# A change to a kernel

A Trainium2 kernel in raw Bass. Each change is traced through the code before it is run; then its result is given, and at the end why.

## The inputs

From the reference program:

~~~python
kernel_name = 'mk_gnn_resnorm_d2_gnn_r32_619fd0'
~~~

The reference program's inputs, by name, type and shape:

~~~text
x: float32 [3125, 128]
src: int32 [100000]
dst: int32 [100000]
edge_weight: float32 [100000]
L0_gnn_Wm: float32 [257, 128]
L0_gnn_bm: float32 [128]
L0_gnn_W1: float32 [256, 128]
L0_gnn_b1: float32 [128]
L0_gnn_W2: float32 [128, 128]
L0_gnn_b2: float32 [128]
L1_gnn_W1l: float32 [256, 128]
L1_gnn_b1l: float32 [256]
L1_gnn_W1r: float32 [256, 128]
L1_gnn_W2l: float32 [128, 256]
L1_gnn_b2l: float32 [128]
L1_gnn_W2r: float32 [128, 256]
~~~

## The kernel

This version passes the check below. Parts that the changes do not touch are left out, as marked.

~~~python
import concourse.bass as bass
from concourse import mybir
from contextlib import ExitStack
P = 128
N = 3125
F = 128
HID2 = 256
E = 100000
NT = -(-N // P)
LASTN = N - (NT - 1) * P
SB = 256
NS = -(-E // SB)
# ... lines 13 to 17 left out
W = 13
COLS = NT * W
AW = N + W
AWORDS = NT * AW // 2
# ... lines 22 to 33 left out
NBL = -(-N // 512)
LATE = NT - 3
ROWS = 4
STEP = -(-P // ROWS)
# ... lines 38 to 44 stand in the diff
    return LASTN if t == NT - 1 else P
def last_group(t):
    return min(NG - 1, 8 * t + 9)
def turn(t):
# ... lines 49 to 51 left out
def columns(j):
    return CHUNKS[j][0] * P, min(CHUNKS[j][1] * P, N)
def parts_of(j):
    t0, t1 = CHUNKS[j]
    whole = min(t1, NT - 1) - t0
    return [(t0, whole, P)] + ([(NT - 1, 1, LASTN)] if t1 == NT else [])
def plan():
# ... lines 59 to 68 left out
    for n, q in enumerate((4, 0, 1, 2, 3)):
# ... lines 70 to 73 left out
PIECES = plan()
LOADS = [c for c, p in enumerate(PIECES) if p[4]]
DRAIN = ((NG + 3, 0, 6), (NG + 4, 6, 10), (NG + 6, 10, 14), (NG + 8, 14, 18), (NG + 9, 18, LATE))
def landings(g):
    return sum(4 - (i in OWN) for i in range(g % GR, g + 1, GR))
def supers(g):
    return range(2 * g, min(2 * g + 2, NS))
# ... lines 81 to 87 stand in the diff
    zs_d = dram("zs_d", [NT * P, F])
    x1_d = dram("x1_d", [NT * P, F])
    r_d = dram("r_d", [NT * P, F])
    g_d = dram("g_d", [NT * P, F])
# ... lines 92 to 99 left out
    with ctx:
        def sb(name, shape, dt=f32):
            return ctx.enter_context(nc.sbuf_tensor(name, shape, dt))
        def sem(name):
            return ctx.enter_context(nc.semaphore(name))
        def carve(base, *shapes):
            at, views = 0, []
            for dt, *dims in shapes:
                words = 1
                for d in dims:
                    words *= d
                words = -(-words // 2) if dt in (bf16, f16) else words
                v = base[:, at:at + words]
                v = v if dt == f32 else v.bitcast(dt)
                n = 1
                for d in dims:
                    n *= d
                v = v[:, 0:n]
                if len(dims) == 2:
                    v = v.rearrange("p (a b) -> p a b", b=dims[1])
                if len(dims) == 3:
                    v = v.rearrange("p (a b c) -> p a b c", b=dims[1], c=dims[2])
                if len(dims) == 4:
                    v = v.rearrange("p (a b c d) -> p a b c d", b=dims[1], c=dims[2], d=dims[3])
                at += words
                views.append(v)
            assert at <= base.shape[1], (at, base.shape)
            return views
        ident = sb("ident", [P, P])
        ones_b = sb("ones_b", [P, P], bf16)
        one_r = sb("one_r", [1, 1])
        eps = sb("eps", [P, 1])
        scale_c = sb("scale_c", [P, NT])
        large = sb("large", [P, 1], i32)
# ... lines 134 to 137 left out
        w1r = sb("w1r", [P, HID2])
# ... lines 139 to 144 left out
        adj = adj_w[:, :].bitcast(bf16).rearrange("p (h n) -> p h n", n=AW)
        (xin, xT, zs_s, dst_i, src_i, w_s, dst_f, src_f, hi_i, hi_f, lo_f, rel, key_f, ends_f, key3_f, key2_f, res,
         wp_s, mask_s, io_i, num_i, num_f, dn_i, dn_f, bad, over, wd, wdT, ww_row, ww_res, ww_p, none_s) = carve(
            adj_w,
            (f32, NT, F), (f32, NT * P), (f32, NT, F),
            (i32, BB, SB), (i32, BB, SB), (f32, BB, SB), (f32, BB, SB), (f32, BB, SB), (i32, BB, SB), (f32, BB, SB),
            (f32, BB, SB), (f32, BB, SB), (f32, BB, SB), (f32, BB, SB), (f32, BB, SB), (f32, BB, P), (f32, BB, SB),
            (bf16, 3, BB, SB), (bf16, BB, SB),
# ... lines 153 to 158 stand in the diff
            area,
            (f32, AW), (f32, F), (f32, P), (bf16, P), (f32, P), (f32, P), (bf16, 3, F), (f32, 2, P), (f32, P), (bf16, WR, 512),
            (i32, 2, NS), (f32, 2, NS), (f32, 2, NS), (bf16, 2, 2 * NG), (bf16, NS + 1),
# ... lines 162 to 164 left out
            (f16, COLS + 1), (bf16, NT + 1), (bf16, W + 1), (bf16, 4, 3 * F), (f32, 1024))
# ... lines 166 to 168 left out
        ws = quad.rearrange("p a b -> p (a b)").bitcast(f32)[:, 0:F]
        def raw(g):
            return aggT[:, 512 * g:512 * g + 512] if g < 3 else raw_l[:, g - 3, :]
# ... lines 172 to 182 stand in the diff
        def part(h):
            return gparts[:, h, :] if h < 20 else late[:, h - 20, :]
        xr_last = gparts[:, NT - 1, :].bitcast(f32)[:, 0:F]
        def x_rows(t):
            return xr_last if t == NT - 1 else xr
# ... lines 188 to 194 stand in the diff
         q_end, q_e, q_x, q_xT, q_a, q_aT, q_h, q_y, q_o, q_r, q_wd, q_w1l, q_w2l, q_w2r, q_bm, q_b2l, q_one) = carve(
            adj_w,
            (i32, 2), (bf16, SB), (bf16, SB), (f32, SB), (f32, 2, F), (f32, SB), (f32, 1), (f32, 2, P), (i32, NT), (f32, NT),
            (i32, SB), (f32, SB), (f32, 2 * NT, SB), (f32, 2, NT), (f32, 2, NT), (f32, NT), (f32, NT),
            (i32, NT), (f32, F), (f32, F), (f32, P), (f32, F), (f32, P), (f32, 2, P), (f32, F), (f32, F), (f32, F),
            (f32, F), (f32, HID2), (f32, 2, F), (f32, 2, F), (f32, F), (f32, F), (f32, P))
        bank = [ctx.enter_context(nc.psum_tensor(f"bank{i}", [P, 512], f32)) for i in range(8)]
        T_BANK, S_BANK, L_BANK, A_BANK, M0, M1 = bank[0:2], bank[2], bank[3], bank[4:6], bank[6], bank[7]
        clean, consts, order = sem("clean"), sem("consts"), sem("order")
        l_x = [sem(f"l_x{i}") for i in range(4)]
        l_src, l_dst, l_w, l_next, l_starts, l_ws, l_par, l_ww = (
            sem(n) for n in ("l_src", "l_dst", "l_w", "l_next", "l_starts", "l_ws", "l_par", "l_ww"))
        src_f_ready, src_T, src_ready = sem("src_f_ready"), sem("src_T"), sem("src_ready")
        dst_f_ready, rows_ready = sem("dst_f_ready"), [sem(f"row_ready{i}") for i in range(4)]
        nat_T, nat_sb = sem("nat_T"), sem("nat_sb")
        w_high, w_rest, w_mid, w_ready0, w_ready = (sem(n) for n in ("w_high", "w_rest", "w_mid", "w_ready0", "w_ready"))
        ww_ready, ww_stored = sem("ww_ready"), sem("ww_stored")
        x_T, x_sb, zs_ps, zs_sb, zs_st = sem("x_T"), sem("x_sb"), sem("zs_ps"), sem("zs_sb"), sem("zs_st")
        wp_st0, wp_st, mask_ready, mask_st = sem("wp_st0"), sem("wp_st"), sem("mask_ready"), sem("mask_st")
        bad_ready, bad_ps, large_ready = sem("bad_ready"), sem("bad_ps"), sem("large_ready")
        wd_T, wd_sb, wc_ps, wc_sb = sem("wd_T"), sem("wd_sb"), sem("wc_ps"), sem("wc_sb")
        raw_ps, raw_sb = sem("raw_ps"), sem("raw_sb")
        l_own_r, l_own = sem("l_own_r"), [sem(f"l_own{i}") for i in range(2)]
        landed = [sem(f"landed{i}") for i in range(GR)]
        l_mask = [sem(f"l_mask{i}") for i in range(MR)]
        l_wp = [sem(f"l_wp{i}") for i in range(WR)]
        l_quad, piece_ps, acc_sb = [sem(f"l_quad{i}") for i in range(2)], sem("piece_ps"), sem("acc_sb")
        t_ps, scanned, sT_ps, st_sb = sem("t_ps"), sem("scanned"), sem("sT_ps"), sem("st_sb")
        made, picked, ae_ps, ae_sb = sem("made"), sem("picked"), sem("ae_ps"), sem("ae_sb")
        l_xr, xr_sb, deg_ps, scale_sb, scale_st = (
            sem(n) for n in ("l_xr", "xr_sb", "deg_ps", "scale_sb", "scale_st"))
        v_ps, hid_sb, o_ps, y_sb, var_sb, sd_sb = (sem(n) for n in ("v_ps", "hid_sb", "o_ps", "y_sb", "var_sb", "sd_sb"))
        x1_sb, x1_T, x1T_sb, zr_ps, zr_sb, parts_sb = (
            sem(n) for n in ("x1_sb", "x1_T", "x1T_sb", "zr_ps", "zr_sb", "parts_sb"))
        x1_st, zr_st = sem("x1_st"), sem("zr_st")
# ... lines 230 to 238 stand in the diff
        q_begin, q_noded, q_noted, q_in = sem("q_begin"), sem("q_noded"), sem("q_noted"), [sem(f"q_in{q}") for q in range(3)]
        q_counted, q_tile = sem("q_counted"), [sem(f"q_tile{q}") for q in range(3)]
        q_got = [sem(f"q_got{q}") for q in range(3)]
        q_ends = [sem(f"q_ends{q}") for q in range(3)]
        q_pe, q_act, q_dve = sem("q_pe"), sem("q_act"), sem("q_dve")
# ... lines 244 to 262 left out
            return table[t * P:(t + m) * P, :].rearrange("(t p) f -> p t f", p=P)
        def slots(k, off):
            return k - off if 0 <= k - off < NG else None
# ... lines 266 to 272 stand in the diff
            return [(c, *p) for c, p in enumerate(PIECES) if p[0] + off == k]
        def width(j):
            return min(512, N - 512 * j)
        def transfers(j):
            return sum(len(parts_of(i)) for i in range(j % 2, j + 1, 2))
        LAST = len(CHUNKS)
        @block.sync
        def _(sp):
# ... lines 281 to 285 left out
            for tile, table in ((wd[:, :], Wm[0:F, :]), (w1a[:, :], W1[0:F, :]), (w1b[:, :], W1[F:2 * F, :]), (w2[:, :], W2),
                                (w1r[:, :], W1rT), (bm_c, bm.rearrange("(p o) -> p o", o=1)),
                                (b1_c, b1.rearrange("(p o) -> p o", o=1)), (b1l_c[:, 0:1], b1l[0:P].rearrange("(p o) -> p o", o=1)),
                                (b1l_c[:, 1:2], b1l[P:HID2].rearrange("(p o) -> p o", o=1)),
# ... lines 290 to 339 left out
            def usual():
                def load_quad(n, stored):
                    _, _, h0, h1, _ = PIECES[LOADS[n]]
# ... lines 343 to 402 left out
                for i, (a, b) in enumerate(((0, 8), (8, 16), (16, 20))):
                    sp.dma_start(gparts[:, a:b, :], tiled(parts_d, a, b - a)).then_inc(l_parts[i], 16)
# ... lines 405 to 407 left out
                sp.dma_start(late[:, 0:NT - 22, :], tiled(parts_d, 20, NT - 22)).then_inc(l_parts[2], 16)
# ... lines 409 to 425 left out
                def load_zr(i):
                    j = ORDER[i]
                    if i:
                        sp.wait_ge(h1_pre, i)
# ... lines 430 to 439 left out
                def store_r(n):
                    t, m = PAIRS[n]
                    sp.wait_ge(r_sb, n + 1)
# ... lines 443 to 453 left out
                sp.dma_start(b2b[:, :], b2l.rearrange("(o f) -> o f", o=1).broadcast_to([P, F])).then_inc(l_b2, 16)
                for j in range(NBL + 1):
                    if j + 1 < NBL:
                        load_zr(j + 1)
                    if j + 2 < NBL:
                        load_scale(j + 2)
                    for n in pairs_of(j - 1):
                        store_r(n)
                        if n >= 1 and n + 3 < len(PAIRS):
                            load_x1(n + 3)
                for i in range(2):
                    sp.wait_ge(r_st[i], 16 * len(range(i, len(PAIRS), 2)))
                sp.wait_ge(h1_ps, NBL)
                def load_scales(j):
                    a, b = columns(j)
                    if j >= 2:
                        sp.wait_ge(scaled, j - 1)
                    sp.dma_start(scT[j % 2][:, 0:b - a], scale_d[0:1, a:b].broadcast_to([P, b - a])).then_inc(l_s2[j % 2], 16)
                def load_rx(j):
                    if j >= 2:
                        sp.wait_ge(added, j - 1)
                    for t, m, k in parts_of(j):
                        o = t - CHUNKS[j][0]
                        sp.dma_start(rx(j)[0:k, o:o + m, :], tiled(r_d, t, m) if k == P else r_d[t * P:N, :].unsqueeze(1)).then_inc(
                            l_rx[j % 2], 16)
                def store_out(j):
                    sp.wait_ge(out_sb, j + 1)
# ... lines 481 to 487 stand in the diff
                for j in range(LAST):
                    if j + 2 < LAST:
                        load_scales(j + 2)
                        load_rx(j + 2)
                    store_out(j)
                for i in range(2):
                    sp.wait_ge(out_st[i], 16 * transfers(LAST - 1 - (LAST - 1 - i) % 2))
# ... lines 495 to 564 left out
        def _(act):
# ... lines 566 to 582 left out
            nc.scalar.copy(src_f[:, :, :], src_i[:, :, :]).then_inc(src_f_ready, 1)
            act.wait_ge(l_dst, 48)
            nc.scalar.copy(dst_f[:, :, :], dst_i[:, :, :]).then_inc(dst_f_ready, 1)
            def copy_xT(j):
                a, b = 512 * j, min(512 * j + 512, N)
                act.wait_ge(x_T, j + 1)
                nc.scalar.copy(xT[:, a:b], bank[2 + j % 2][:, 0:b - a]).then_inc(x_sb, 1)
# ... lines 590 to 592 left out
            nc.scalar.copy(wp_s[:, 0, 0, :], w_s[:, 0, :]).then_inc(w_high, 1)
            nc.scalar.copy(wp_s[:, 0, 1:BB, :], w_s[:, 1:BB, :]).then_inc(w_high, 1)
# ... lines 595 to 597 left out
            nc.scalar.copy(wp_s[:, 1, 0, :], res[:, 0, :]).then_inc(w_mid, 1)
            copy_xT(4)
            act.wait_ge(w_rest, 2)
            nc.scalar.copy(wp_s[:, 1, 1:BB, :], res[:, 1:BB, :]).then_inc(w_mid, 1)
            copy_xT(5)
            copy_xT(6)
            def copy_raw(g):
                act.wait_ge(raw_ps, g + 1)
                nc.scalar.copy(raw(g), L_BANK[:, :]).then_inc(raw_sb, 1)
            copy_raw(0)
            for n, (u, tile) in enumerate(((0, lo_n), (1, lo_n), (0, key_n), (1, key_n), (0, key3_n), (1, key3_n))):
# ... lines 609 to 611 left out
                nc.scalar.copy(tile[:, u, 0:NS], bank[(6, 7, 0, 1)[n % 4]][:, 0:NS]).then_inc(nat_sb, 1)
            act.wait_ge(nat_T, 7)
            nc.scalar.copy(key2_n[:, 0:NS], bank[0][:, 0:NS]).then_inc(nat_sb, 1)
            copy_raw(2)
            act.wait_ge(wd_T, 1)
            nc.scalar.copy(wdT[:, :], bank[5][:, 0:P]).then_inc(wd_sb, 1)
# ... lines 618 to 625 left out
            def usual():
                starts = []
                def adjacent(g):
                    for s in supers(g):
# ... lines 630 to 638 left out
                        nc.scalar.copy(aggT[:, bass.ds(at, W)], A_BANK[s % 2][:, 384:384 + W]).then_inc(ae_sb, 1)
                def messages(g):
# ... lines 641 to 644 left out
                    nc.scalar.copy(St[:, 0:n], S_BANK[:, 0:n]).then_inc(st_sb, 1)
                def copy_xr(t):
                    act.wait_ge(deg_ps, t + 1)
                    nc.scalar.copy(xTt[:, 0:size(t)], M1[:, P:P + size(t)]).then_inc(xr_sb, 1)
                def root(t):
                    act.wait_ge(var_sb, t + 1)
                    nc.scalar.activation(sd[0:size(t), 0:1], mv[0:size(t), 0, 1:2], ACT.Sqrt, bias=eps[0:size(t), :]).then_inc(sd_sb, 1)
                def copy_x1T(t):
# ... lines 653 to 655 left out
                    nc.scalar.copy(zr[:, 0, 0:size(t)], M0[:, 384:384 + size(t)]).then_inc(x1T_sb, 1)
                def copy_zr(t):
                    act.wait_ge(zr_ps, t + 1)
                    for a in range(2):
                        last = nc.scalar.activation(zr[:, a, 0:size(t)], M1[:, (2 + a) * P:(2 + a) * P + size(t)], ACT.Identity, bias=b1l_c[:, a:a + 1])
# ... lines 661 to 674 left out
                    for t in tiles(k, 4):
                        copy_xr(t)
                def relu(i):
# ... lines 678 to 704 stand in the diff
                    nc.scalar.copy(q_out[:, :, :], bank[1][:, 0:SB].rearrange("p (u f) -> p u f", f=F)).then_inc(q_act, 1)
                def runs(q):
                    run(q, 0)
# ... lines 708 to 713 left out
                for t in range(NT):
                    k, at = size(t), pe_at(0) + PE_RUN + 5 * t
                    act.wait_ge(q_pe, at + 1)
                    nc.scalar.copy(q_xT[:, 0:k], bank[0][:, 0:k]).then_inc(q_act, 1)
                    act.wait_ge(q_pe, at + 3)
                    nc.scalar.copy(q_aT[:, 0:k], bank[2][:, 0:k]).then_inc(q_act, 1)
                    act.wait_ge(q_pe, at + 4)
                    nc.scalar.activation(q_h[:, 0, 0:k], bank[3][:, 0:k], ACT.Relu, bias=b1_c).then_inc(q_act, 1)
                    act.wait_ge(q_dve, dve_at(1) - NT * 7 + 7 * t + 5)
                    nc.scalar.activation(sd[0:k, 0:1], mv[0:k, 0, 1:2], ACT.Sqrt, bias=eps[0:k, :]).then_inc(q_act, 1)
                runs(1)
                for t in range(NT):
                    k, at = size(t), pe_at(1) + PE_RUN + 3 * t
                    act.wait_ge(q_pe, at + 1)
                    nc.scalar.copy(q_xT[:, 0:k], bank[0][:, 0:k])
                    nc.scalar.copy(q_aT[:, 0:k], bank[2][:, 0:k]).then_inc(q_act, 1)
# ... lines 730 to 734 left out
                for t in range(NT):
                    k = size(t)
                    act.wait_ge(q_dve, dve_at(2) + DVE_RUN + 5 * t + 3)
                    nc.scalar.activation(sd[0:k, 0:1], mv[0:k, 0, 1:2], ACT.Sqrt, bias=eps[0:k, :]).then_inc(q_act, 1)
            by_shape(act, usual, general)
        @block.gpsimd
        def _(pool):
# ... lines 742 to 744 left out
            nc.gpsimd.affine_select(out=ident[:, :], in_=ident[:, :], compare_op=ALU.not_equal, fill=1.0, base=0,
                                    pattern=[[-1, P]], channel_multiplier=1).then_inc(consts, 1)
            pool.wait_ge(src_ready, 1)
            def gathers(g):
                if GR <= g < GR + RAW:
                    pool.wait_ge(raw_ps, g - GR + 1)
                elif g >= GR:
# ... lines 752 to 756 left out
            for g in range(RAW):
                gathers(g)
            pool.wait_ge(zs_st, 16 * NX)
# ... lines 760 to 765 stand in the diff
                def run(q, i, table, loads):
                    pool.wait_ge(q_in[q], i * IN + loads)
                    pool.sem_inc(q_noted, 1)
# ... lines 769 to 794 left out
        def _(dve):
# ... lines 796 to 804 left out
            nc.vector.memset(ident[:, :], 0.0).then_inc(clean, 1)
# ... lines 806 to 831 left out
            nc.vector.tensor_scalar(mask_s[:, :, :], ends_f[:, :, :], 0.5, -2 * BIG, ALU.subtract, ALU.mult).then_inc(mask_ready, 1)
# ... lines 833 to 841 left out
            nc.vector.tensor_tensor(ww_p[0:1, 2, :], ww_res[0:1, :], ww_p[0:1, 1, :], ALU.subtract).then_inc(ww_ready, 1)
            rows_out(0)
            dve.wait_ge(w_high, 1)
            nc.vector.tensor_tensor(res[:, 0, :], w_s[:, 0, :], wp_s[:, 0, 0, :], ALU.subtract).then_inc(w_rest, 1)
            dve.wait_ge(w_high, 2)
            nc.vector.tensor_tensor(res[:, 1:BB, :], w_s[:, 1:BB, :], wp_s[:, 0, 1:BB, :], ALU.subtract).then_inc(w_rest, 1)
# ... lines 848 to 851 left out
            nc.vector.tensor_tensor(wp_s[:, 2, 0, :], res[:, 0, :], wp_s[:, 1, 0, :], ALU.subtract).then_inc(w_ready0, 1)
            dve.wait_ge(src_f_ready, 1)
            nc.vector.scalar_tensor_tensor(lo_f[:, :, :], hi_f[:, :, :], -float(P), src_f[:, :, :], ALU.mult, ALU.add).then_inc(rows_ready[0], 1)
            rows_out(3)
            dve.wait_ge(w_mid, 2)
            nc.vector.tensor_tensor(wp_s[:, 2, 1:BB, :], res[:, 1:BB, :], wp_s[:, 1, 1:BB, :], ALU.subtract).then_inc(w_ready, 1)
            rows_out(4)
            nc.vector.scalar_tensor_tensor(key_f[:, :, :], hi_f[:, :, :], float(W), rel[:, :, :], ALU.mult, ALU.add).then_inc(rows_ready[1], 1)
            rows_out(5)
            nc.vector.scalar_tensor_tensor(key3_f[:, :, :], rel[:, :, :], 1.0, ends_f[:, :, :], ALU.add, ALU.mult).then_inc(rows_ready[2], 1)
            rows_out(6)
            link(nc.vector.tensor_tensor(key2_f[:, :, :], dst_f[:, :, P:SB], after.broadcast_to([P, BB, P]), ALU.is_equal))
            nc.vector.scalar_tensor_tensor(key2_f[:, :, :], hi_f[:, :, P:SB], 1.0, key2_f[:, :, :], ALU.add, ALU.mult).then_inc(rows_ready[3], 1)
# ... lines 865 to 881 left out
            def usual():
# ... lines 883 to 948 left out
                def normed(t):
# ... lines 950 to 952 left out
                    nc.vector.tensor_scalar(hid(t)[0:k, :], tmp[0:k, :], mv[0:k, 0, 0:1], rs[0:k, 0:1], ALU.subtract, ALU.mult).then_inc(x1_sb, 1)
                def three_parts(t):
# ... lines 955 to 962 left out
                    nc.vector.tensor_tensor(p[:, 2, :], rest, p[:, 1, :], ALU.subtract).then_inc(parts_sb, 1)
# ... lines 964 to 984 left out
                def mean(i):
                    j = ORDER[i]
                    n = width(j)
                    dve.wait_ge(l1_ps, i + 1)
# ... lines 989 to 992 left out
                    nc.vector.tensor_tensor(m, m, scT[i % 2][:, 0:n], ALU.mult).then_inc(mean_sb, 1)
                def joined(i):
                    n = width(ORDER[i])
                    dve.wait_ge(h1_ps, i + 1)
                    dve.wait_ge(l_zr, 16 * (i + 1))
                    if i >= 2:
                        dve.wait_ge(gr_ps, pairs_of(i - 2)[-1] + 1)
                    dve.wait_ge(zr_ps, NT)
                    for a in range(2):
                        last = nc.vector.tensor_tensor(hB[:, i % 2, a, 0:n], bank[3 + a][:, 0:n], zrT[:, a, 0:n], ALU.add)
                    last.then_inc(h1_pre, 1)
                def split(n):
                    t, m = PAIRS[n]
                    k = size(t)
                    b = bank[5 + n % 3][0:k, 0:m * HID2].rearrange("p (t f) -> p t f", f=HID2)
# ... lines 1008 to 1020 stand in the diff
                        mean(j + 1)
                    if j < NBL:
                        joined(j)
                    for n in pairs_of(j - 1):
                        split(n)
                def with_bias(j):
                    dve.wait_ge(l_b2, 16)
                    dve.wait_ge(l_rx[j % 2], 16 * transfers(j))
                    for t, m, k in parts_of(j):
                        r = rx(j)[0:k, t - CHUNKS[j][0]:t - CHUNKS[j][0] + m, :]
                        link(nc.vector.tensor_tensor(r, r, b2b[0:k, :].unsqueeze(1).broadcast_to([k, m, F]), ALU.add))
                def scale(j):
                    a, b = columns(j)
                    dve.wait_ge(l2_ps, j + 1)
# ... lines 1035 to 1041 stand in the diff
                        dve.wait_ge(out_st[j % 2], 16 * transfers(j - 2))
# ... lines 1043 to 1056 stand in the diff
                        last = nc.vector.bn_aggr(mv2[0:k, j % 2, o, :], st2[0:k, j % 2, o, :])
                    last.then_inc(z_var, 1)
                def result(j):
                    dve.wait_ge(z_sd, j + 1)
                    for t, m, k in parts_of(j):
                        o = t - CHUNKS[j][0]
                        last = nc.vector.reciprocal(rs2[0:k, j % 2, o:o + m], sd2[0:k, j % 2, o:o + m])
# ... lines 1064 to 1079 stand in the diff
                nc.vector.memset(q_cnt[:, :, :], 0.0)
                nc.vector.memset(q_one[:, :], 1.0)
                nc.vector.tensor_copy(node[:, :], node_i[:, :]).then_inc(q_dve, 1)
                def run(q, i):
# ... lines 1084 to 1088 left out
                    m, op0, op1 = (q_mask, ALU.min, ALU.max) if q == 0 else (q_on, ALU.mult, ALU.add)
# ... lines 1090 to 1114 left out
                def normal(at, k, sums):
                    dve.wait_ge(q_dve, at)
                    nc.vector.bn_stats(st[0:k, 0, :], q_y[0:k, :]).then_inc(q_dve, 1)
# ... lines 1118 to 1122 left out
                    nc.vector.tensor_scalar(q_o[0:k, :], q_y[0:k, :], mv[0:k, 0, 0:1], rs[0:k, 0:1], ALU.subtract, ALU.mult).then_inc(q_dve, 1)
# ... lines 1124 to 1131 left out
                nc.vector.tensor_tensor(q_scl[:, :], q_cnt[:, 0, :], q_cnt[:, 1, :], ALU.subtract).then_inc(q_dve, 1)
# ... lines 1133 to 1139 left out
                nc.vector.tensor_tensor(q_scl[:, :], q_scl[:, :], q_has[:, :], ALU.mult).then_inc(q_dve, 1)
                for t in range(NT):
# ... lines 1142 to 1147 left out
                    nc.vector.tensor_scalar(q_a[0:k, :], q_a[0:k, :], q_has[0:k, t:t + 1], None, ALU.mult).then_inc(q_dve, 1)
# ... lines 1149 to 1154 left out
                for t in range(NT):
# ... lines 1156 to 1158 left out
                    nc.vector.tensor_scalar(q_a[0:k, :], q_e[0:k, :], q_scl[0:k, t:t + 1], None, ALU.mult).then_inc(q_dve, 1)
# ... lines 1160 to 1163 left out
                for t in range(NT):
# ... lines 1165 to 1168 left out
                    nc.vector.scalar_tensor_tensor(q_y[0:k, :], q_e[0:k, :], q_scl[0:k, t:t + 1], q_x[0:k, :], ALU.mult, ALU.add).then_inc(q_dve, 1)
# ... lines 1170 to 1172 left out
        def _(pe):
# ... lines 1174 to 1256 left out
            nc.tensor.transpose(bank[5][:, 0:P], wd[:, :], ident[:, :]).then_inc(wd_T, 1)
# ... lines 1258 to 1267 left out
            def usual():
# ... lines 1269 to 1295 left out
                def degrees(t):
# ... lines 1297 to 1305 left out
                    nc.tensor.transpose(M1[:, P:P + k], x_rows(t)[0:k, :], ident[0:k, 0:k]).then_inc(deg_ps, 1)
# ... lines 1307 to 1317 left out
                def x1_transposed(t):
                    k = size(t)
                    pe.wait_ge(x1_sb, t + 1)
                    nc.tensor.transpose(M0[:, 384:384 + k], hid(t)[0:k, :], ident[0:k, 0:k]).then_inc(x1_T, 1)
# ... lines 1322 to 1328 left out
                def products_of(o, a, b, h, row, start, stop):
                    k = size(h)
                    for i in range(3):
                        last = nc.tensor.matmul(o[:, 0:b - a], row[0:k, i * F:(i + 1) * F], adj[0:k, h, a:b],
                                                start=start and i == 0, stop=stop and i == 2)
                    return last
# ... lines 1335 to 1352 left out
                def layer1(i, h0, h1):
# ... lines 1354 to 1358 left out
                    if h1 == NT:
                        last.then_inc(l1_ps, 1)
# ... lines 1361 to 1400 left out
                def hidden(i):
# ... lines 1402 to 1404 left out
                    if i:
                        pe.wait_ge(h1_pre, i)
# ... lines 1407 to 1410 left out
                def out1(n):
                    t0, m = PAIRS[n]
                    i = ORDER.index(t0 // 4)
                    pe.wait_ge(h1_sb, i + 1)
                    if n >= 3:
                        pe.wait_ge(r_sb, n - 2)
                    for t in range(t0, t0 + m):
                        k, c = size(t), t % 4 * P
                        o = bank[5 + n % 3][0:k, (t - t0) * HID2:(t - t0 + 1) * HID2]
                        for a in range(2):
                            last = nc.tensor.matmul(o, hB[:, i % 2, a, c:c + k], w2lr[a], start=a == 0, stop=a == 1)
                    last.then_inc(gr_ps, 1)
                pe.wait_ge(zr_sb, NT)
                for j in range(NBL + 1):
                    if j < NBL:
# ... lines 1426 to 1428 left out
                    if j + 3 < NBL:
                        layer1(j + 3, LATE, NT)
                def back(j):
                    pe.wait_ge(scaled, j + 1)
                    if j >= 2:
# ... lines 1434 to 1453 stand in the diff
                def run(q, i):
                    pe.wait_ge(q_got[q], i * LANDED + LANDED)
                    if q == 0:
                        nc.tensor.matmul(bank[0][:, 0:SB], ww9[0:9, :], q_wp[0:9, :], start=True, stop=False)
                    for u in range(2):
                        last = nc.tensor.matmul(bank[0][:, u * P:(u + 1) * P], q_rows[:, u, :], ident[:, :], start=q > 0, stop=q > 0 or u == 1)
                    last.then_inc(q_pe, 1)
                    pe.wait_ge(q_dve, i * 3 + (dve_at(q) + 1 + 2))
                    for u in range(2):
                        last = nc.tensor.transpose(bank[1][:, u * P:(u + 1) * P], q_S[:, u * P:(u + 1) * P], ident[:, :])
# ... lines 1464 to 1471 left out
                for t in range(NT):
                    k, at, act_now = size(t), dve_at(1) - NT * 7 + 7 * t, act_at(0) + ACT_RUN + 4 * t
                    pe.wait_ge(q_tile[0], 32 * t + 16)
                    nc.tensor.transpose(bank[0][:, 0:k], q_x[0:k, :], ident[0:k, 0:k]).then_inc(q_pe, 1)
# ... lines 1476 to 1479 left out
                    nc.tensor.transpose(bank[2][:, 0:k], q_a[0:k, :], ident[0:k, 0:k]).then_inc(q_pe, 1)
# ... lines 1481 to 1487 left out
                for t in range(NT):
# ... lines 1489 to 1491 left out
                    nc.tensor.transpose(bank[2][:, 0:k], q_a[0:k, :], ident[0:k, 0:k]).then_inc(q_pe, 1)
# ... lines 1493 to 1525 left out
~~~

## The check

Each version is built for the chip and then run in the instruction-level simulator with its race detector on. The run must end, and the outputs must be finite and agree with the reference within bounds. A version can fail by a data race, a semaphore race, a deadlock, NaN or inf, wrong values, a read of memory that it has not written, or a refusal by the build. The simulator fills memory that was never written with NaN and refuses most reads of bytes that still belong to an earlier tile.

## Change 1, to the kernel above

~~~diff
--- before.py
+++ after.py
@@ -38,7 +38,12 @@
 OWN = tuple(range(STEP + 6, NG - 2, STEP))
 MERGED = 22 * P
 ORDER = (5, 0, 1, 2, 3, 4, 6)
+PAIRS = [(t, min(2, NT - t)) for j in ORDER for t in range(4 * j, min(4 * j + 4, NT), 2)]
+PAIR_STARTS = [t for t, m in PAIRS]
+SOURCES = [h for t, m in PAIRS for h in range(t, t + m)]
 CHUNKS = ((0, 4), (4, 8), (8, 12), (12, 16), (16, 20), (20, 23), (23, NT))
+MOST = 18
+CR = 8
 NODES = "a source node, which is below N"
 STARTS = "a superbatch's first destination node, which is below N"
 def size(t):
@@ -81,7 +86,7 @@
 def edges(g):
     return len(supers(g)) * SB
 def gnn_kernel(nc, x, src, dst, w, Wm, bm, W1, b1, W2, b2, W1lT, b1l, W1rT, W2lT, b2l, W2rT, out):
-    f32, i32, bf16, f16 = mybir.dt.float32, mybir.dt.int32, mybir.dt.bfloat16, mybir.dt.float16
+    f32, i32, bf16, f16, f32r = mybir.dt.float32, mybir.dt.int32, mybir.dt.bfloat16, mybir.dt.float16, mybir.dt.float32r
     ALU, ACT = mybir.AluOpType, mybir.ActivationFunctionType
     def dram(name, shape, dt=f32):
         return nc.dram_tensor(name, shape, dt, kind="Internal").ap()
@@ -153,6 +158,7 @@
             (i32, 512), (i32, BB), (f32, BB), (i32, BB), (f32, BB), (f32, 4, BB), (f32, 5), (f32, F), (f32, F),
             (f32, F), (f32, F), (bf16, 3, F), (bf16, 2))
         AREA = 15776
+        area_at = nc.sbuf_base
         area = sb("area", [P, AREA])
         (aggT, xr, xTt, hasB, tmp, hT, pt, zr, scB, edge,
          src_n, lo_n, key_n, key3_n, key2_n, gring, hot_l, hot_d, hot_x, S, St, mask, sel, i_key, i_hi, i_rel, quad, raw_w) = carve(
@@ -172,11 +178,25 @@
         wp9 = edge[0:9]
         d0_r = edge[64:65].bitcast(i32).rearrange("p a b -> p (a b)")
         own_r = edge[96:97].bitcast(i32)
-        (_, x1_0, gres, b2b, _, w1l, w2_0, gparts, late, w2_1, sc_0, zrT, hB, sc_1, x1_1) = carve(
+        (_, x1_0, b2b, _, w1l, w2_0, gparts, late, zrT, hB, w2_1, sc_0, sc_1, x1_1) = carve(
             area,
-            (f32, AW), (f32, 2, 2, F), (f32, 2, F), (f32, F), (f32, 384 - F), (f32, HID2), (f32, HID2),
-            (bf16, NT, 3 * F), (bf16, NT - 20, 3 * F), (f32, HID2), (f32, 512), (f32, 2, 512), (f32, 2, 2, 512),
+            (f32, AW), (f32, 2, 2, F), (f32, F), (f32, 512), (f32, HID2), (f32, HID2),
+            (bf16, NT, 3 * F), (bf16, NT - 20, 3 * F), (f32, 2, 512), (f32, 2, 2, 512), (f32, HID2), (f32, 512),
             (f32, 512), (f32, 2, 2, F))
+        G_AT = AW + 5 * F + 512 + 2 * HID2
+        RING_AT = G_AT + (2 * NT - 20) * 3 * F // 2
+        def rounded(name, shape, at):
+            return nc.alloc_sbuf_tensor_at(name, shape, f32r, offset=area_at + 4 * at)
+        g_most = rounded("g_most", [P, MOST, 2, F], G_AT)
+        g_few = rounded("g_few", [P, NT - MOST, 2, F], 0)
+        counts = rounded("counts", [P, CR, 512], RING_AT)
+        def g_of(h):
+            n = SOURCES.index(h)
+            return g_most[:, n] if n < MOST else g_few[:, n - MOST]
+        def g_pair(n):
+            t, m = PAIRS[n]
+            at = SOURCES.index(t)
+            return g_most[0:size(t), at:at + m] if at < MOST else g_few[0:size(t), at - MOST:at - MOST + m]
         w2lr, scT = (w2_0, w2_1), (sc_0, sc_1)
         def x1g(n):
             return (x1_0, x1_1)[n % 4 // 2][:, n % 2]
@@ -188,7 +208,10 @@
         hT_last = gparts[:, NT - 2, :].bitcast(f32)[:, 0:F]
         def hid(t):
             return hT_last if t == NT - 1 else hT
-        ev, yv, st2, mv2, sd2, rs2 = carve(area, (f32, 2, 512), (f32, 2, 4, F), (f32, 2, 4, 6), (f32, 2, 4, 2), (f32, 2, 4), (f32, 2, 4))
+        (_, ev0, yv0, st2, mv2, sd2, rs2) = carve(
+            area, (f32, (NT - MOST) * 2 * F), (f32, 512), (f32, 4, F), (f32, 2, 4, 6), (f32, 2, 4, 2), (f32, 2, 4), (f32, 2, 4))
+        (_, yv1, ev1) = carve(area, (f32, G_AT - 2 * HID2 - 512), (f32, 4, F), (f32, 512))
+        ev, yv = (ev0, ev1), (yv0, yv1)
         def rx(j):
             return (x1_0, x1_1)[j % 2].rearrange("p a b f -> p (a b) f")
         (q_idx, q_mask, q_wp, q_on, q_rows, q_S, q_carry, q_out, node_i, node, q_dst_i, q_dst, q_junk, q_acc, q_cnt, q_has, q_scl,
@@ -230,9 +253,10 @@
         l_parts = [sem(f"l_parts{i}") for i in range(3)]
         l_tail, l_b2, l_zr, l_sc, l_x1 = sem("l_tail"), sem("l_b2"), sem("l_zr"), [sem(f"l_sc{i}") for i in range(2)], [sem(f"l_x1{i}") for i in range(4)]
         l1_ps, mean_sb, h1_ps, h1_pre, h1_sb = (sem(n) for n in ("l1_ps", "mean_sb", "h1_ps", "h1_pre", "h1_sb"))
-        gr_ps, g_high, g_rest, g_mid, g_sb, r_sb = (sem(n) for n in ("gr_ps", "g_high", "g_rest", "g_mid", "g_sb", "r_sb"))
+        gr_ps, g_high, g_sb, r_sb = (sem(n) for n in ("gr_ps", "g_high", "g_sb", "r_sb"))
         r_st = [sem(f"r_st{i}") for i in range(2)]
         l_rx, l_s2 = [sem(f"l_rx{i}") for i in range(2)], [sem(f"l_s2{i}") for i in range(2)]
+        cast_act, cast_pool, cast_dve, l2_step = (sem(n) for n in ("cast_act", "cast_pool", "cast_dve", "l2_step"))
         l2_ps, scaled, y_ps, added, z_var, z_sd, out_sb = (
             sem(n) for n in ("l2_ps", "scaled", "y_ps", "added", "z_var", "z_sd", "out_sb"))
         out_st = [sem(f"out_st{i}") for i in range(2)]
@@ -266,7 +290,10 @@
         def tiles(k, off):
             return [t for t in range(NT) if turn(t) + off == k]
         SLOTS = NG + 5 + 17
-        PAIRS = [(t, min(2, NT - t)) for j in ORDER for t in range(4 * j, min(4 * j + 4, NT), 2)]
+        def caster(u):
+            return "pool" if u < 3 else ("act", "pool", "act", "dve")[u % NT % 4]
+        def casts_before(u, who):
+            return len([i for i in range(u) if caster(i) == who])
         def pairs_of(i):
             return [n for n, (t, m) in enumerate(PAIRS) if i >= 0 and t // 4 == ORDER[i]]
         def pieces(k, off=0):
@@ -481,7 +508,7 @@
                     for t, m, k in parts_of(j):
                         o = t - CHUNKS[j][0]
                         sp.dma_start(tiled(out, t, m) if k == P else out[t * P:N, :].unsqueeze(1),
-                                     yv[0:k, j % 2, o:o + m, :]).then_inc(out_st[j % 2], 16)
+                                     yv[j % 2][0:k, o:o + m, :]).then_inc(out_st[j % 2], 16)
                 for j in range(2):
                     load_scales(j)
                     load_rx(j)
@@ -678,27 +705,36 @@
                     j = ORDER[i]
                     act.wait_ge(h1_pre, i + 1)
                     nc.scalar.activation(hB[:, i % 2, :, 0:width(j)], hB[:, i % 2, :, 0:width(j)], ACT.Relu).then_inc(h1_sb, 1)
-                def of_pair(n, i):
-                    t, m = PAIRS[n]
-                    return gparts[0:size(t), t:t + m, i * F:(i + 1) * F]
                 def split(n):
                     t, m = PAIRS[n]
                     k = size(t)
                     act.wait_ge(gr_ps, n + 1)
-                    nc.scalar.copy(of_pair(n, 0), bank[5 + n % 3][0:k, 0:m * HID2].rearrange("p (t f) -> p t f", f=HID2)[:, :, 0:F]).then_inc(g_high, 1)
-                    act.wait_ge(g_rest, n + 1)
-                    nc.scalar.copy(of_pair(n, 1), gres[0:k, 0:m, :]).then_inc(g_mid, 1)
+                    nc.scalar.copy(g_pair(n)[:, :, 0, :], bank[5 + n % 3][0:k, 0:m * HID2].rearrange("p (t f) -> p t f", f=HID2)[:, :, 0:F]).then_inc(g_high, 1)
+                def cast(u):
+                    j, i = divmod(u, NT)
+                    a, b = columns(j)
+                    if u >= CR:
+                        act.wait_ge(l2_step, u - CR + 1)
+                    else:
+                        act.wait_ge(gr_ps, len(PAIRS))
+                    nc.scalar.copy(counts[0:size(SOURCES[i]), u % CR, 0:b - a], adj[0:size(SOURCES[i]), SOURCES[i], a:b]).then_inc(cast_act, 1)
+                def roots_of(j):
+                    act.wait_ge(z_var, j + 1)
+                    for t, m, k in parts_of(j):
+                        o = t - CHUNKS[j][0]
+                        last = nc.scalar.activation(sd2[0:k, j % 2, o:o + m], mv2[0:k, j % 2, o:o + m, 1], ACT.Sqrt, bias=eps[0:k, :])
+                    last.then_inc(z_sd, 1)
                 for j in range(NBL + 1):
                     if j < NBL:
                         relu(j)
                     for n in pairs_of(j - 1):
                         split(n)
-                for j in range(LAST):
-                    act.wait_ge(z_var, j + 1)
-                    for t, m, k in parts_of(j):
-                        o = t - CHUNKS[j][0]
-                        last = nc.scalar.activation(sd2[0:k, j % 2, o:o + m], mv2[0:k, j % 2, o:o + m, 1], ACT.Sqrt, bias=eps[0:k, :])
-                    last.then_inc(z_sd, 1)
+                for u in range(LAST * NT):
+                    if caster(u) == "act":
+                        cast(u)
+                    if u > NT and u % NT == 20:
+                        roots_of(u // NT - 1)
+                roots_of(LAST - 1)
             def general():
                 def run(q, i):
                     act.wait_ge(q_pe, i * 2 + (pe_at(q) + 2))
@@ -760,6 +796,20 @@
             def usual():
                 for g in range(RAW, NG):
                     gathers(g)
+                def cast(u):
+                    j, i = divmod(u, NT)
+                    a, b = columns(j)
+                    if u >= CR:
+                        pool.wait_ge(l2_step, u - CR + 1)
+                    elif u >= 3:
+                        pool.wait_ge(gr_ps, len(PAIRS))
+                    else:
+                        pool.wait_ge(l1_ps, NBL)
+                        pool.wait_ge(h1_pre, NBL)
+                    nc.gpsimd.tensor_copy(counts[0:size(SOURCES[i]), u % CR, 0:b - a], adj[0:size(SOURCES[i]), SOURCES[i], a:b]).then_inc(cast_pool, 1)
+                for u in range(LAST * NT):
+                    if caster(u) == "pool":
+                        cast(u)
             def general():
                 pool.wait_ge(q_begin, 16 * 6)
                 nc.gpsimd.iota(node_i[:, :], pattern=[[P, NT]], base=0, channel_multiplier=1).then_inc(q_noded, 1)
@@ -1008,13 +1058,17 @@
                     a = x1g(n)[0:k, 0:m, :]
                     dve.wait_ge(l_x1[n % 4], 16 * (n // 4 + 1))
                     dve.wait_ge(g_high, n + 1)
-                    if n:
-                        dve.wait_ge(g_sb, n)
-                    nc.vector.tensor_tensor(gres[0:k, 0:m, :], b[:, :, 0:F], gparts[0:k, t:t + m, 0:F], ALU.subtract).then_inc(g_rest, 1)
+                    high = g_pair(n)[:, :, 0, :].bitcast(f32)
+                    nc.vector.tensor_tensor(g_pair(n)[:, :, 1, :], b[:, :, 0:F], high, ALU.subtract).then_inc(g_sb, 1)
                     nc.vector.tensor_tensor(a, b[:, :, F:2 * F], a, ALU.add).then_inc(r_sb, 1)
-                    dve.wait_ge(g_mid, n + 1)
-                    nc.vector.tensor_tensor(gparts[0:k, t:t + m, 2 * F:3 * F], gres[0:k, 0:m, :],
-                                            gparts[0:k, t:t + m, F:2 * F], ALU.subtract).then_inc(g_sb, 1)
+                def cast(u):
+                    j, i = divmod(u, NT)
+                    a, b = columns(j)
+                    if u >= CR:
+                        dve.wait_ge(l2_step, u - CR + 1)
+                    else:
+                        dve.wait_ge(gr_ps, len(PAIRS))
+                    nc.vector.tensor_copy(counts[0:size(SOURCES[i]), u % CR, 0:b - a], adj[0:size(SOURCES[i]), SOURCES[i], a:b]).then_inc(cast_dve, 1)
                 mean(0)
                 for j in range(NBL + 1):
                     if j + 1 < NBL:
@@ -1035,7 +1089,7 @@
                     dve.wait_ge(l_s2[j % 2], 16 * (j // 2 + 1))
                     if j >= 2:
                         dve.wait_ge(y_ps, j - 1)
-                    nc.vector.tensor_tensor(ev[:, j % 2, 0:b - a], bank[j % 2][:, 0:b - a], scT[j % 2][:, 0:b - a], ALU.mult).then_inc(scaled, 1)
+                    nc.vector.tensor_tensor(ev[j % 2][:, 0:b - a], bank[j % 2][:, 0:b - a], scT[j % 2][:, 0:b - a], ALU.mult).then_inc(scaled, 1)
                 def residual(j):
                     dve.wait_ge(y_ps, j + 1)
                     if j >= 2:
@@ -1043,14 +1097,14 @@
                         dve.wait_ge(z_sd, j - 1)
                     for t, m, k in parts_of(j):
                         o = t - CHUNKS[j][0]
-                        last = nc.vector.tensor_tensor(yv[0:k, j % 2, o:o + m, :], bank[3 + j % 2][0:k, o * P:(o + m) * P].rearrange("p (t f) -> p t f", f=F),
+                        last = nc.vector.tensor_tensor(yv[j % 2][0:k, o:o + m, :], bank[3 + j % 2][0:k, o * P:(o + m) * P].rearrange("p (t f) -> p t f", f=F),
                                                        rx(j)[0:k, o:o + m, :], ALU.add)
                     last.then_inc(added, 1)
                     dve.wait_ge(added, j + 1)
                     tiles_of = range(CHUNKS[j][1] - CHUNKS[j][0])
                     for o in tiles_of:
                         k = size(CHUNKS[j][0] + o)
-                        last = nc.vector.bn_stats(st2[0:k, j % 2, o, :], yv[0:k, j % 2, o, :])
+                        last = nc.vector.bn_stats(st2[0:k, j % 2, o, :], yv[j % 2][0:k, o, :])
                     link(last)
                     for o in tiles_of:
                         k = size(CHUNKS[j][0] + o)
@@ -1064,16 +1118,24 @@
                     link(last)
                     for o in range(CHUNKS[j][1] - CHUNKS[j][0]):
                         k = size(CHUNKS[j][0] + o)
-                        y = yv[0:k, j % 2, o, :]
+                        y = yv[j % 2][0:k, o, :]
                         last = nc.vector.tensor_scalar(y, y, mv2[0:k, j % 2, o, 0:1], rs2[0:k, j % 2, o:o + 1], ALU.subtract, ALU.mult)
                     last.then_inc(out_sb, 1)
-                with_bias(0)
-                for j in range(LAST):
-                    scale(j)
-                    residual(j)
-                    if j + 1 < LAST:
-                        with_bias(j + 1)
-                    result(j)
+                for u in range(LAST * NT):
+                    j, i = divmod(u, NT)
+                    if caster(u) == "dve":
+                        cast(u)
+                    if j and i == 3:
+                        scale(j - 1)
+                    if j and i == 15:
+                        residual(j - 1)
+                    if j and i == 23:
+                        result(j - 1)
+                    if i == 24:
+                        with_bias(j)
+                scale(LAST - 1)
+                residual(LAST - 1)
+                result(LAST - 1)
             def general():
                 dve.wait_ge(q_begin, 16 * 6)
                 dve.wait_ge(q_noded, 1)
@@ -1434,20 +1496,26 @@
                         pe.wait_ge(added, j - 1)
                     for t in range(*CHUNKS[j]):
                         k, o = size(t), (t - CHUNKS[j][0]) * P
-                        last = nc.tensor.transpose(bank[3 + j % 2][0:k, o:o + F], ev[:, j % 2, o:o + k], ident[:, :])
+                        last = nc.tensor.transpose(bank[3 + j % 2][0:k, o:o + F], ev[j % 2][:, o:o + k], ident[:, :])
                     last.then_inc(y_ps, 1)
                 pe.wait_ge(mean_sb, NBL)
                 for j in range(LAST):
                     a, b = columns(j)
                     if j >= 2:
                         pe.wait_ge(scaled, j - 1)
-                    for n, (t0, m) in enumerate(PAIRS):
-                        if j == 0:
-                            pe.wait_ge(g_sb, n + 1)
-                        if j and n == 3:
+                    w = b - a + (b - a) % 2
+                    for i, h in enumerate(SOURCES):
+                        u, k = j * NT + i, size(h)
+                        if j == 0 and h in PAIR_STARTS:
+                            pe.wait_ge(g_sb, PAIR_STARTS.index(h) + 1)
+                        if j and i == 6:
                             back(j - 1)
-                        for h in range(t0, t0 + m):
-                            last = products_of(bank[j % 2], a, b, h, gparts[:, h, :], n == 0 and h == t0, h == NT - 1)
+                        pe.wait_ge({"act": cast_act, "pool": cast_pool, "dve": cast_dve}[caster(u)], casts_before(u, caster(u)) + 1)
+                        for part_of in range(2):
+                            last = nc.tensor.matmul(bank[j % 2][:, 0:w], g_of(h)[0:k, part_of, :], counts[0:k, u % CR, 0:w],
+                                                    start=i == 0 and part_of == 0, stop=i == NT - 1 and part_of == 1)
+                        if i < NT - 1:
+                            last.then_inc(l2_step, 1)
                     last.then_inc(l2_ps, 1)
                 back(LAST - 1)
             def general():
~~~

### Trace

1. Hunks in order.
 - Constants: `PAIRS` moves to module level; `PAIR_STARTS`, `SOURCES`, `MOST = 18` and `CR = 8` are new.
 - `f32r` is named, and `area_at` records the base of `area`.
 - The layer-2 carve of `area` is reordered. `g_most`, `g_few` and `counts` are placed over it by offset.
 - `ev`, `yv` and the small statistics get new places.
 - Semaphores: `g_rest` and `g_mid` go; `cast_act`, `cast_pool`, `cast_dve` and `l2_step` come.
 - `caster` and `casts_before` share 175 casts among three engines.
 - Store of `yv`: index form only.
 - Activation queue: `split` becomes one copy; casts and `roots_of` are interleaved.
 - Pool: casts.
 - Vector: a two-part split, casts, and a rescheduled scale/residual/result.
 - PE: two f32r matmuls per source from `g_of(h)` and `counts`.

2. Carve in words. `AW` = 3125 + 13 = 3138.
 - `x1_0` 3138–3650, `b2b` 3650–3778, blank 3778–4290, `w1l` 4290–4546, `w2_0` 4546–4802.
 - `gparts` 25·384/2 = 4800 words, 4802–9602. `late` 5·192 = 960, 9602–10562.
 - `zrT` 10562–11586, `hB` 11586–13634, `w2_1` 13634–13890.
 - `sc_0` 13890–14402, `sc_1` 14402–14914, `x1_1` 14914–15426.
 
 The end is below `AREA = 15776`, so the carve's assert holds.

3. Placed tensors. `G_AT = AW + 5 * F + 512 + 2 * HID2` = 4802, the start of `gparts`. `g_most` is 18·256 = 4608 words, 4802–9410. `g_few` is 7·256 = 1792 words, 0–1792. `RING_AT = G_AT + (2 * NT - 20) * 3 * F // 2` = 4802 + 5760 = 10562, the start of `zrT`. `counts` is 8·512 = 4096 words, 10562–14658.
 
 Slots: 0 at 10562, 1 at 11074, 2 at 11586–12098, 3 at 12098, 4 at 12610, 5 at 13122, 6 at 13634–14146, 7 at 14146–14658. Six slots fill `zrT` and `hB` exactly. Slots 6 and 7 cover `w2_1`, all of `sc_0`, and half of `sc_1`.

4. Are `sc_0` and `sc_1` still in use while the ring runs? `load_scales(j)` does `sp.dma_start(scT[j % 2][:, 0:b - a], ...)`, and `scale(j)` reads `scT[j % 2][:, 0:b - a]`. Chunk 0 has b − a = 512, so `load_scales(0)` writes words 13890–14402.
 
 Cast u = 6 has `6 % 4 = 2`, so the Activation engine writes slot 6, words 13634–14146. Its wait is `act.wait_ge(gr_ps, len(PAIRS))`. The load stands after `sp.wait_ge(r_st[i], ...)` and `sp.wait_ge(h1_ps, NBL)`. Neither waits for the other: the cast has no wait on `l_s2`, and the load none on `cast_act`. The shared words are 13890–14146, so two writes are unordered.
 
 Later trips repeat it. Cast 7 (Vector, slot 7) covers 14146–14402 of `sc_0` and 14402–14658 of `sc_1`. Cast 14 writes slot 6 after `l2_step` reaches 7, yet `scale(0)` reads `sc_0` only at j = 1, i = 3. This conflict is present on every schedule, since no semaphore path orders the pair.

5. The early Pool casts. For u < 3 the waits are `l1_ps` ≥ 7 and `h1_pre` ≥ 7. Cast 2 writes slot 2, words 11586–12098, 512 columns. That is `hB[:, 0, 0, :]`. `joined(6)` wrote `hB[:, 6 % 2, a, 0:n]`, with `width(6)` = 53, and its completion raises `h1_pre` to 7. `relu(6)` waits for the same `h1_pre` ≥ 7, and then reads and writes `hB[:, 0, :, 0:53]`. `out1` for tile 24 reads it afterwards. Pool and Activation are therefore released by the same increment onto the same words 11586–11639.
 
 Could the Pool wait imply the relu was done? `h1_sb` and `gr_ps` are not waited for by u < 3; only the `elif u >= 3` branch waits for `gr_ps`. This is a second unordered pair, and it can overwrite hidden values.

6. Does `l2_step` stall? It rises only `if i < NT - 1`, 24 per chunk. After step s it stands at s + 1 − floor((s + 1)/25). Cast u needs u − 7. Cast 32 needs 25, reached at step 25. Cast 174 needs 167, reached at step 172. Each needed step lies before the cast's own step, so the ring progresses; near the end it acts as two slots.

7. Other waits. At j, i = 3 Vector runs `scale(j - 1)`, which needs `l2_ps` ≥ j, already reachable from earlier casts. PE's `back(j - 1)` at i = 6 then finds `scaled`. `residual(j - 1)` at i = 15 finds `y_ps`, Activation's `roots_of(j - 1)` at i = 20 finds `z_var`, and `result(j - 1)` at i = 23 finds `z_sd`. Vector cast 23 at j = 6 needs only step 21 of that chunk, supplied by casts before or at act 20. No cycle shows.

8. Last chunk: columns 2944–3125 are 181 wide, so `w` = 182. Column 181 of each slot was filled by earlier, wider casts at 128 rows, and only 181 columns of the bank are read by `scale`. No unwritten read arises there.

9. `ev0` 1792–2304, `yv0` 2304–2816, and statistics to 2896 stay under 3138. `yv1` 3778–4290 and `ev1` 4290–4802 stay clear of `g_most`. Banks 0/1 are handed over by `scaled`, and banks 3/4 by `added`.

10. Operand legality: both matmul operands are f32r, the bank output is 512 fp32 at most, and the Trainium skill's rule of one 2 KiB bank per matmul holds. Pool reads and writes SBUF only, as the Trainium skill requires of GpSimd on the PSUM page. Nothing printed shows a refusal.

11. Ranking. The new split and schedule hold. The ring's address does not: slot 2 meets a live `hB` half under a shared release, and slots 6 and 7 lie over the live scale rows. The `hB` pair is met first, and the `scT` pair follows. Wrong values could also result, but with the detector on the unordered accesses should be reported before the comparison. The forecast is a data race.

Verdict before the run: it fails with a data race (chance of passing: 3 in 100).

### Result

The version was refused by the build.

~~~text
AssertionError: SBUF tensor g_most_49 offset=185356 not aligned to 32
  line 1591, in kernel: gnn_kernel(nc, *args)
  line 190, in gnn_kernel: g_most = rounded("g_most", [P, MOST, 2, F], G_AT)
  line 189, in rounded: return nc.alloc_sbuf_tensor_at(name, shape, f32r, offset=area_at + 4 * at)
~~~

## Trying a fix

The build refuses `g_most` at byte 185356, which is 12 past a multiple of 32. With `G_AT` = 4802, 19208 bytes, `area_at` was 166148. Both terms are off: 4 and 8 bytes past a multiple. `area_at = nc.sbuf_base` is read before `area` is allocated, likely where the 156900-byte `adj_w` ends; that puts `adj_w` at 9248, a multiple of 32, so `area` likely starts at the rounded 166176. The repair must round the base up and make each offset a multiple of 8 words. `RING_AT` = 10562 slips likewise, and causes the overlaps of trace steps 4 and 5. Starting the ring behind `g_most` cures those: the early casts' waits on `l1_ps` and `h1_pre` then match `late` and `zrT`.

~~~diff
--- before.py
+++ after.py
@@ -159,5 +159,5 @@
             (f32, F), (f32, F), (bf16, 3, F), (bf16, 2))
         AREA = 15776
-        area_at = nc.sbuf_base
+        area_at = -(-nc.sbuf_base // 32) * 32
         area = sb("area", [P, AREA])
         (aggT, xr, xTt, hasB, tmp, hT, pt, zr, scB, edge,
@@ -184,6 +184,6 @@
             (bf16, NT, 3 * F), (bf16, NT - 20, 3 * F), (f32, 2, 512), (f32, 2, 2, 512), (f32, HID2), (f32, 512),
             (f32, 512), (f32, 2, 2, F))
-        G_AT = AW + 5 * F + 512 + 2 * HID2
-        RING_AT = G_AT + (2 * NT - 20) * 3 * F // 2
+        G_AT = -(-(AW + 5 * F + 512 + 2 * HID2) // 8) * 8
+        RING_AT = G_AT + MOST * 2 * F
         def rounded(name, shape, at):
             return nc.alloc_sbuf_tensor_at(name, shape, f32r, offset=area_at + 4 * at)
~~~

`G_AT` becomes 4808 and `RING_AT` 9416, both multiples of 8 words. The ring ends at 13512, before `w2_1` at 13634 and both scale rows. Slots 0 to 2 end at 10952, inside `zrT`, so no early cast meets `hB`. `yv1` and `ev1` move six words and end at 4808, where `g_most` starts. The remaining risks are the rounded base, which rests on the allocator, and layer-1 reads of `gparts` in left-out lines. A pass is likelier than not. Chance of passing: 76 in 100.

The patched version passed the check.

The run confirms that the three placements build and that the patched ring and aligned layout pass; it did not run on a chip. The patch cures the fault for the check and gives up no part of the change. "Must round the base up" is too strong, and so is the demand on each offset: rounding the sum inside `rounded` also answers the message, although that alone does not remove the overlaps of steps 4 and 5. Where `adj_w` and `area` start is a guess at left-out lines. No hunk was tested alone.

## Why change 1 failed

The rule comes from the message: `alloc_sbuf_tensor_at` refuses an offset that is not a multiple of 32. No base, rounded or not, could have satisfied all three placements: `g_few` needs one that leaves 0, `g_most` and `counts` one that leaves 24. Before the change, the tensors that the printed lines lay over `area` were `carve` views of it, so their word offsets were not put to that test.

On a chip. The build refuses this version, so no program exists and nothing reaches a chip.

The trace in hindsight. Step 10 went wrong: "Nothing printed shows a refusal" rested on operand legality alone. Step 3 worked out words 4802, 0 and 10562 but never turned them into byte offsets. It took for granted that `alloc_sbuf_tensor_at` accepts any word. Given the 32-byte rule, 4802·4 and 0 leave different remainders, so the printed lines showed a refusal without the value of `nc.sbuf_base`.

The overlaps of steps 4 and 5 follow from the code but were not run, since the build stopped first; step 11 ranked them without an earlier check of the builder. The patched version has neither: slot 2 is 10440–10952, below `hB` at 11586, and the ring ends at 13512, below `sc_0` at 13890. The recounts in steps 6 and 8 hold. Step 1 took `area_at` for the base of `area`, although `nc.sbuf_base` is read before `area` is allocated. If `area` starts at the rounded 166176, as the fix supposes, every placed tensor of the refused version lies seven words lower than steps 3 to 5 and 9 say. The overlaps of steps 4 and 5 then remain, but `g_most` starts at word 4795 and meets the end of `ev1`, so step 9 is false in that point. Step 7 slipped in one clause: step 21 of a chunk also needs Pool's cast 21, which comes after act 20; that cast needs only step 19, so its conclusion that no cycle shows still holds.

To carry over. When a change places tensors by explicit offset with `alloc_sbuf_tensor_at`, convert each word offset to bytes, add the base and take the sum modulo 32. Where the base is not known, compare the remainders of the offsets. At the alignment of 32 that the message names, two placements with different remainders over one base cannot both be accepted unless their sums are rounded.
